# Retiming the expert-weight high/low splits between ScalarE and GpSimd in the software-pipelined job loop

A Trainium2 kernel in raw Bass, reviewed for correctness before it was run.

## The reference

~~~python
import numpy as np
import jax
import jax.numpy as jnp
def _softmax(x, axis=-1):
    return jax.nn.softmax(x, axis=axis)
def _gelu(x):
    return jax.nn.gelu(x, approximate=True)
def _silu(x):
    return jax.nn.silu(x)
def _sigmoid(x):
    return jax.nn.sigmoid(x)
def _layernorm(x, axis=-1, eps=1e-05):
    m = jnp.mean(x, axis=axis, keepdims=True)
    v = jnp.var(x, axis=axis, keepdims=True)
    return (x - m) / jnp.sqrt(v + eps)
def _scatter_add(tgt, idx, src, axis=0):
    return tgt.at[idx].add(src)
def _segment_sum(src, seg, n):
    return jax.ops.segment_sum(src, seg, n)
kernel_name = 'mk_audio_tower_d1_tok_audfeat512_r4_846b75'
def setup_inputs(seed: int=0):
    np.random.seed(seed)
    _w = jnp.asarray
    def _rec_inputs():
        import jax
        import jax.numpy as jnp
        _rk = jax.random.key(seed)
        x = -0.000392918 + 0.999932 * jax.random.normal(jax.random.fold_in(_rk, 1), (64, 125, 32), jnp.float32)
        return x
    x = _rec_inputs()
    def _L0_tok_setup():
        import jax, jax.numpy as jnp
        import numpy as np
        PATCH_LEN = 16
        STRIDE = 8
        IN_FEATS = 32
        D_MODEL = 128
        key = jax.random.key(seed)
        k1, k2, k3 = jax.random.split(key, 3)
        B, L, F = (128, 1024, IN_FEATS)
        x = jax.random.normal(k1, (B, L, F), dtype=jnp.float32)
        fan_in = IN_FEATS * PATCH_LEN
        bound = 1.0 / np.sqrt(fan_in)
        W = jax.random.uniform(k2, (D_MODEL, fan_in), dtype=jnp.float32, minval=-bound, maxval=bound)
        b = jax.random.uniform(k3, (D_MODEL,), dtype=jnp.float32, minval=-bound, maxval=bound)
        return {'x': x, 'W': W, 'b': b}
    _L0_tok_all = _L0_tok_setup()
    _L0_tok_in = {k: v for k, v in _L0_tok_all.items() if k in ('W', 'b')}
    del _L0_tok_all
    def _L0_attn_setup():
        import jax, jax.numpy as jnp
        import numpy as np
        NUM_HEAD = 8
        DIM_MODEL = 128
        DIM_HEAD = DIM_MODEL // NUM_HEAD
        LN_EPS = 1e-05
        key = jax.random.key(seed)
        ks = jax.random.split(key, 12)
        B, L, D = (4, 512, DIM_MODEL)
        s = 0.02
        return {'x': jax.random.normal(ks[0], (B, L, D), dtype=jnp.float32), 'Wq': jax.random.normal(ks[1], (D, D), dtype=jnp.float32) * s, 'bq': jnp.zeros((D,), dtype=jnp.float32), 'Wk': jax.random.normal(ks[2], (D, D), dtype=jnp.float32) * s, 'bk': jnp.zeros((D,), dtype=jnp.float32), 'Wv': jax.random.normal(ks[3], (D, D), dtype=jnp.float32) * s, 'bv': jnp.zeros((D,), dtype=jnp.float32), 'Wo': jax.random.normal(ks[4], (D, D), dtype=jnp.float32) * s, 'bo': jnp.zeros((D,), dtype=jnp.float32), 'gamma': jnp.ones((D,), dtype=jnp.float32), 'beta': jnp.zeros((D,), dtype=jnp.float32)}
    _L0_attn_all = _L0_attn_setup()
    _L0_attn_in = {k: v for k, v in _L0_attn_all.items() if k in ('Wq', 'bq', 'Wk', 'bk', 'Wv', 'bv', 'Wo', 'bo', 'gamma', 'beta')}
    del _L0_attn_all
    def _L0_ffn_setup():
        import jax, jax.numpy as jnp
        import numpy as np
        D_IN, D_HID, E, K = (128, 512, 10, 2)
        KS = (9, 1)
        def conv1d_same(x, w, b):
            y = jax.lax.conv_general_dilated(x, w, window_strides=(1,), padding='SAME', dimension_numbers=('NCH', 'OIH', 'NCH'))
            return y + b[None, :, None]
        key = jax.random.key(seed)
        ks = jax.random.split(key, 16)
        s = 0.02
        B, T = (2, 512)
        return {'x': jax.random.normal(ks[0], (B, T, D_IN), jnp.float32), 'rc_w1': jax.random.normal(ks[1], (D_IN, D_IN, 3), jnp.float32) * s, 'rc_b1': jnp.zeros((D_IN,), jnp.float32), 'rc_w2': jax.random.normal(ks[2], (E, D_IN, 3), jnp.float32) * s, 'rc_b2': jnp.zeros((E,), jnp.float32), 'sh_w1': jax.random.normal(ks[3], (D_HID, D_IN, KS[0]), jnp.float32) * s, 'sh_b1': jnp.zeros((D_HID,), jnp.float32), 'sh_w2': jax.random.normal(ks[4], (D_IN, D_HID, KS[1]), jnp.float32) * s, 'sh_b2': jnp.zeros((D_IN,), jnp.float32), 'e_w1': jax.random.normal(ks[5], (E, D_IN, D_HID), jnp.float32) * s, 'e_b1': jnp.zeros((E, D_HID), jnp.float32), 'e_w2': jax.random.normal(ks[6], (E, D_HID, D_IN), jnp.float32) * s, 'e_b2': jnp.zeros((E, D_IN), jnp.float32), 'ln_g': jnp.ones((D_IN,), jnp.float32), 'ln_b': jnp.zeros((D_IN,), jnp.float32)}
    _L0_ffn_all = _L0_ffn_setup()
    _L0_ffn_in = {k: v for k, v in _L0_ffn_all.items() if k in ('rc_w1', 'rc_b1', 'rc_w2', 'rc_b2', 'sh_w1', 'sh_b1', 'sh_w2', 'sh_b2', 'e_w1', 'e_b1', 'e_w2', 'e_b2', 'ln_g', 'ln_b')}
    del _L0_ffn_all
    return {'x': x, 'L0_tok_W': _L0_tok_in['W'], 'L0_tok_b': _L0_tok_in['b'], 'L0_attn_Wq': _L0_attn_in['Wq'], 'L0_attn_bq': _L0_attn_in['bq'], 'L0_attn_Wk': _L0_attn_in['Wk'], 'L0_attn_bk': _L0_attn_in['bk'], 'L0_attn_Wv': _L0_attn_in['Wv'], 'L0_attn_bv': _L0_attn_in['bv'], 'L0_attn_Wo': _L0_attn_in['Wo'], 'L0_attn_bo': _L0_attn_in['bo'], 'L0_attn_gamma': _L0_attn_in['gamma'], 'L0_attn_beta': _L0_attn_in['beta'], 'L0_ffn_rc_w1': _L0_ffn_in['rc_w1'], 'L0_ffn_rc_b1': _L0_ffn_in['rc_b1'], 'L0_ffn_rc_w2': _L0_ffn_in['rc_w2'], 'L0_ffn_rc_b2': _L0_ffn_in['rc_b2'], 'L0_ffn_sh_w1': _L0_ffn_in['sh_w1'], 'L0_ffn_sh_b1': _L0_ffn_in['sh_b1'], 'L0_ffn_sh_w2': _L0_ffn_in['sh_w2'], 'L0_ffn_sh_b2': _L0_ffn_in['sh_b2'], 'L0_ffn_e_w1': _L0_ffn_in['e_w1'], 'L0_ffn_e_b1': _L0_ffn_in['e_b1'], 'L0_ffn_e_w2': _L0_ffn_in['e_w2'], 'L0_ffn_e_b2': _L0_ffn_in['e_b2'], 'L0_ffn_ln_g': _L0_ffn_in['ln_g'], 'L0_ffn_ln_b': _L0_ffn_in['ln_b']}
def reference(x, L0_tok_W, L0_tok_b, L0_attn_Wq, L0_attn_bq, L0_attn_Wk, L0_attn_bk, L0_attn_Wv, L0_attn_bv, L0_attn_Wo, L0_attn_bo, L0_attn_gamma, L0_attn_beta, L0_ffn_rc_w1, L0_ffn_rc_b1, L0_ffn_rc_w2, L0_ffn_rc_b2, L0_ffn_sh_w1, L0_ffn_sh_b1, L0_ffn_sh_w2, L0_ffn_sh_b2, L0_ffn_e_w1, L0_ffn_e_b1, L0_ffn_e_w2, L0_ffn_e_b2, L0_ffn_ln_g, L0_ffn_ln_b):
    import jax
    import jax.numpy as jnp
    def _L0_tok_ref(x, W, b):
        import jax, jax.numpy as jnp
        import numpy as np
        PATCH_LEN = 16
        STRIDE = 8
        IN_FEATS = 32
        D_MODEL = 128
        B, L, F = x.shape
        num_patches = 1 + (L - PATCH_LEN) // STRIDE
        idx = jnp.arange(num_patches)[:, None] * STRIDE + jnp.arange(PATCH_LEN)[None, :]
        patches = x[:, idx, :]
        P = patches.reshape(B, num_patches, PATCH_LEN * F)
        return jnp.einsum('bnk,dk->bnd', P, W) + b
    def _L0_attn_ref(x, Wq, bq, Wk, bk, Wv, bv, Wo, bo, gamma, beta):
        import jax, jax.numpy as jnp
        import numpy as np
        NUM_HEAD = 8
        DIM_MODEL = 128
        DIM_HEAD = DIM_MODEL // NUM_HEAD
        LN_EPS = 1e-05
        B, L, D = x.shape
        H, dh = (NUM_HEAD, D // NUM_HEAD)
        Q = x @ Wq.T + bq
        K = x @ Wk.T + bk
        V = x @ Wv.T + bv
        Q = Q.reshape(B * H, L, dh)
        K = K.reshape(B * H, L, dh)
        V = V.reshape(B * H, L, dh)
        scale = dh ** (-0.5)
        attn = jax.nn.softmax(jnp.einsum('bqd,bkd->bqk', Q, K) * scale, axis=-1)
        context = jnp.einsum('bqk,bkd->bqd', attn, V)
        context = context.reshape(B, L, D)
        out = context @ Wo.T + bo
        out = out + x
        mu = jnp.mean(out, axis=-1, keepdims=True)
        var = jnp.mean(jnp.square(out - mu), axis=-1, keepdims=True)
        out = (out - mu) / jnp.sqrt(var + LN_EPS) * gamma + beta
        return out
    def _L0_ffn_ref(x, rc_w1, rc_b1, rc_w2, rc_b2, sh_w1, sh_b1, sh_w2, sh_b2, e_w1, e_b1, e_w2, e_b2, ln_g, ln_b):
        import jax, jax.numpy as jnp
        import numpy as np
        D_IN, D_HID, E, K = (128, 512, 10, 2)
        KS = (9, 1)
        def conv1d_same(x, w, b):
            y = jax.lax.conv_general_dilated(x, w, window_strides=(1,), padding='SAME', dimension_numbers=('NCH', 'OIH', 'NCH'))
            return y + b[None, :, None]
        B, T, d = x.shape
        residual = x
        xt = jnp.transpose(x, (0, 2, 1))
        rc = conv1d_same(xt, rc_w1, rc_b1)
        rc = jax.nn.gelu(rc, approximate=False)
        rc = conv1d_same(rc, rc_w2, rc_b2)
        logits = jnp.transpose(rc, (0, 2, 1)).reshape(-1, E)
        vals, idx = jax.lax.top_k(logits, K)
        gv = jax.nn.softmax(vals, axis=-1)
        N = logits.shape[0]
        gates = jnp.zeros((N, E), x.dtype).at[jnp.arange(N)[:, None], idx].set(gv)
        x2 = x.reshape(-1, d)
        h = jnp.einsum('nd,edh->enh', x2, e_w1) + e_b1[:, None, :]
        h = jax.nn.elu(h)
        eo = jnp.einsum('enh,ehd->end', h, e_w2) + e_b2[:, None, :]
        y = jnp.einsum('end,ne->nd', eo, gates).reshape(B, T, d)
        sh = conv1d_same(xt, sh_w1, sh_b1)
        sh = jax.nn.silu(sh)
        sh = conv1d_same(sh, sh_w2, sh_b2)
        sh = jnp.transpose(sh, (0, 2, 1))
        z = residual + y + sh
        mu = jnp.mean(z, axis=-1, keepdims=True)
        var = jnp.mean(jnp.square(z - mu), axis=-1, keepdims=True)
        return (z - mu) * jax.lax.rsqrt(var + 1e-05) * ln_g + ln_b
    h = _L0_tok_ref(x, L0_tok_W, L0_tok_b)
    h = h + _L0_attn_ref(_layernorm(h, axis=-1), L0_attn_Wq, L0_attn_bq, L0_attn_Wk, L0_attn_bk, L0_attn_Wv, L0_attn_bv, L0_attn_Wo, L0_attn_bo, L0_attn_gamma, L0_attn_beta)
    h = h + _L0_ffn_ref(_layernorm(h, axis=-1), L0_ffn_rc_w1, L0_ffn_rc_b1, L0_ffn_rc_w2, L0_ffn_rc_b2, L0_ffn_sh_w1, L0_ffn_sh_b1, L0_ffn_sh_w2, L0_ffn_sh_b2, L0_ffn_e_w1, L0_ffn_e_b1, L0_ffn_e_w2, L0_ffn_e_b2, L0_ffn_ln_g, L0_ffn_ln_b)
    return h
_drawn_inputs = setup_inputs
def setup_inputs(seed=0):
    import zlib
    import numpy as np
    out = dict(_drawn_inputs(seed))
    spreads = {'L0_attn_bq': (0.0, 0.8),
     'L0_attn_bk': (0.0, 0.8),
     'L0_attn_bv': (0.0, 0.8),
     'L0_attn_bo': (0.0, 0.1),
     'L0_attn_gamma': (1.0, 0.2),
     'L0_attn_beta': (0.0, 0.1),
     'L0_ffn_rc_b1': (0.0, 0.46),
     'L0_ffn_rc_b2': (0.0, 0.1),
     'L0_ffn_sh_b1': (0.0, 0.763),
     'L0_ffn_sh_b2': (0.0, 0.1),
     'L0_ffn_e_b1': (0.0, 0.719),
     'L0_ffn_e_b2': (0.0, 0.302),
     'L0_ffn_ln_g': (1.0, 0.2),
     'L0_ffn_ln_b': (0.0, 0.1)}
    factors = {'L0_attn_Wq': 8.0, 'L0_attn_Wk': 8.0, 'L0_attn_Wv': 6.325, 'L0_attn_Wo': 5.605}
    for name, (base, spread) in spreads.items():
        noise = np.random.default_rng([zlib.crc32(name.encode()), seed]).standard_normal(out[name].shape)
        drawn = base * np.exp(spread * noise) if base else spread * noise
        out[name] = jnp.asarray(drawn.astype(out[name].dtype))
    for name, factor in factors.items():
        out[name] = (out[name] * factor).astype(out[name].dtype)
    return out
~~~

## The kernel before

This version passed the check below.

Parts that the change does not touch are left out, as marked.

~~~python
from collections import namedtuple
from contextlib import ExitStack
import numpy as np
import concourse.bass as bass
from concourse import mybir
F32 = mybir.dt.float32
F32R = mybir.dt.float32r
ALU = mybir.AluOpType
ACT = mybir.ActivationFunctionType
AX = mybir.AxisListType
P = 128
B, LX, FEATS = 64, 125, 32
STRIDE, PATCH = 8, 16
T = 1 + (LX - PATCH) // STRIDE
N = B * T
NT = N // P
D = 128
KP = PATCH * FEATS // P
JX = 2 * (T - 1) + KP
H, DH = 8, 16
R = H * T
EPS = 1e-5
NEG = -1e30
E, DHID = 10, 512
HC = DHID // P
KSH, KRC = 9, 3
HALVES = [(0, 512), (512, N)]
X_PARTS = [2, 4, NT]
TILES = [range(0, 4), range(4, NT)]
TILE_RANGE = [slice(0, 4), slice(4, NT)]
G4 = 4
NG = B // G4
C_BQ, C_BK, C_BV, C_RC1 = range(4)
C_SH1 = 4
C_E1 = C_SH1 + HC
C_SH2 = C_E1 + E * HC
C_E2 = C_SH2 + 1
C_N = C_E2 + E
R_TOK, R_BO, R_GAMMA, R_BETA, R_RC2, R_LNG, R_LNB = range(7)
R_N = 7
KQ = H + 3 * DH
VCOLS = 32 + DH
HW = N // 2
FHALVES = [(0, HW), (HW, N)]
END_TILES = [range(0, HW // P), range(HW // P, NT)]
NC1 = 2
Job = namedtuple("Job", "expert chunk")
JOBS = [Job(e, c) for e in [None] + list(range(E)) for c in range(HC)]
NJ = len(JOBS)
NU = E + 1
OUT0 = 4
NHID, NTT = 5, 3
NRAW, NWE, NGB = 4, 3, 3
LAG = 4
END_LAG = LAG
ACT_TILES = 2
LX_JOB, GT_STEP = 1, 3
NET = 4
CTX_PARTS = [(0, 32), (32, 48), (48, B)]
QKV_BANK = [(4, 5), (6, 7), (0, 1)]
def last_job(e):
    return HC * (e + 2) - 1
SPLITS = {0: [(1, 0), (1, 1)], 1: [(2, 0), (2, 1)]}
for _e in range(NWE, E):
    SPLITS[last_job(_e - NWE) + LAG + 1] = [(_e, 0)]
    SPLITS[last_job(_e - NWE) + LAG + 3] = [(_e, 1)]
GATES = {last_job(_e - NGB) + END_LAG + 1: _e for _e in range(NGB, E)}
def dve_low(j):
    return j % 2 == 1
def lows(j, dve):
    return sum(dve_low(n) == dve for n in range(j + 1))
def ending(step):
    u, c = divmod(step - END_LAG, HC)
    return u if u >= 0 and c == HC - 1 else None
def conv_pieces(taps, half):
    lo, hi = FHALVES[half]
    mid = taps // 2
    out = []
    for tap in [mid] + [k for k in range(taps) if k != mid]:
        d = (tap - mid) * B
        a, b = max(lo, -d), min(hi, N - d)
        if a < b:
            out.append((tap, a, b, a + d))
    return out
def build(nc, xT, wtok, wqkvo, wrc1, wrc2, wsh1, wsh2, we1, we2, cols, rows, qmask, kmask, ident, tri, out):
    with ExitStack() as ctx:
        def sb(name, shape, dt=F32, scope=ctx):
            return scope.enter_context(nc.sbuf_tensor(name, shape, dt))
        sems = {}
        def S(name):
            if name not in sems:
                sems[name] = ctx.enter_context(nc.semaphore(name))
            return sems[name]
        xT_s = sb("xT_s", [P, 2, JX // 2, B])
        wtok_s = sb("wtok_s", [P, KP, D])
        wqkvo_s = sb("wqkvo_s", [P, 4, D])
        wrc2_s = sb("wrc2_s", [P, KRC, E])
        wrc1_s = sb("wrc1_s", [P, KRC, D])
        wrc1_h = sb("wrc1_h", [P, KRC, D], F32R)
        wrc1_l = sb("wrc1_l", [P, KRC, D], F32R)
        raw = sb("raw", [P, KSH * DHID])
        wsh1_h = sb("wsh1_h", [P, KSH, DHID], F32R)
        wsh1_l = sb("wsh1_l", [P, KSH, DHID], F32R)
        wsh2_s = sb("wsh2_s", [P, HC, D])
        wsh2_h = sb("wsh2_h", [P, HC, D], F32R)
        wsh2_l = sb("wsh2_l", [P, HC, D], F32R)
        cols_s = sb("cols_s", [P, C_N])
        hcol = sb("hcol", [P, HC])
        rows_s = sb("rows_s", [P, R_N, D])
        ident_s = sb("ident_s", [P, P])
        tri_s = sb("tri_s", [P, E, E])
        rawr = raw[:].rearrange("p (s n) -> p s n", n=KSH * DHID // NRAW)[:, :, 0:2 * DHID]
        raw9 = raw[:].rearrange("p (k n) -> p k n", k=KSH)
        h = sb("h", [P, NT, D])
        x1 = sb("x1", [P, NT, D])
        x1bo = sb("x1bo", [P, NT, D])
        hbeta = sb("hbeta", [P, NT, D])
        xnT = sb("xnT", [P, N])
        cT = sb("cT", [P, T, B])
        xh = sb("xh", [P, N], F32R)
        xl = sb("xl", [P, N], F32R)
        gatesT = cT[0:E].rearrange("e l b -> e (l b)")
        o, on, rT, h2 = x1bo, x1, xnT, h
        zT = x1bo[:].rearrange("p i d -> p (i d)")
        yt = [t[:].rearrange("p i d -> p (i d)") for t in (x1, hbeta)]
        spare = xT_s[:].rearrange("p a j b -> p (a j b)")
        cx = spare[:, 0:2 * N].rearrange("p (l k b) -> p l k b", k=2, b=B)
        x3 = spare[:, 0:NT * D].rearrange("p (i d) -> p i d", d=D)
        z = spare[:, NT * D:2 * NT * D].rearrange("p (i d) -> p i d", d=D)
        stats = sb("stats", [P, 4, NT, 6])
        mv = sb("mv", [P, 4, NT, 2])
        veps = sb("veps", [P, 4, NT])
        rstd = sb("rstd", [P, 4, NT])
        nmr = sb("nmr", [P, 4, NT])
        mhalf = sb("mhalf", [P, NT])
        b2c = sb("b2c", [P, E])
        mx = sb("mx", [R, B])
        nmx = sb("nmx", [R, B], F32R)
        ones_f = sb("ones_f", [R, B])
        ones_r = sb("ones_r", [R, B], F32R)
        qm_f = sb("qm_f", [H, R])
        km_f = sb("km_f", [H, R])
        att = ExitStack()
        QR = sb("QR", [KQ + 1, R, B], F32R, att)
        KR = sb("KR", [KQ + 1, R, B], F32R, att)
        qk = sb("qk", [P, 4, N], F32R, att)
        vT = sb("vT", [P, N], F32, att)
        VR = sb("VR", [P, VCOLS, B], F32, att)
        ET = qk[:].bitcast(F32).rearrange("p n (j r) -> p n j r", r=R)[:, :, 0:G4]
        att.close()
        ctx_rows = ExitStack()
        CR = sb("CR", [DH, R * 2, B], F32, ctx_rows)
        ctx_rows.close()
        CR4 = CR[:].rearrange("e (r k) b -> e r k b", k=2)
        WE_h = sb("WE_h", [P, NWE, 2 * DHID], F32R)
        WE_l = sb("WE_l", [P, NWE, 2 * DHID], F32R)
        Gb = sb("Gb", [P, NGB, N])
        rr = sb("rr", [P, 2, N])
        ex = sb("ex", [P, 2, N])
        tt = sb("tt", [P, NTT, N])
        hh = sb("hh", [P, NHID, 2, NC1 + HW], F32R)
        hl = sb("hl", [P, NHID, 2, NC1 + HW], F32R)
        L = sb("L", [P, NT, E])
        m1 = sb("m1", [P, NT])
        Ld = sb("Ld", [P, NT, E])
        Lx = sb("Lx", [P, NT, E])
        gt, eq = (Gb[:, k, 0:NT * E * E].rearrange("p (i e f) -> p i e f", i=NT, e=E) for k in range(2))
        rank = sb("rank", [P, NT, E])
        gates = sb("gates", [P, NT, E])
        den = sb("den", [P, NT])
        v_dram = nc.dram_tensor("v_feat", (D, N), F32, kind="Internal").ap()
        qk_dram = nc.dram_tensor("qk_feat", (4, D, N), F32, kind="Internal").ap()
        g_dram = nc.dram_tensor("gates_feat", (E, N), F32, kind="Internal").ap()
        psum = ctx.enter_context(nc.psum_tensor("psum", [P, 8, 512], F32))
        ps = [psum[:, i, :] for i in range(8)]
        block = ctx.enter_context(nc.Block())
        def halves(ap):
            return ap.rearrange("p (h n) -> p h n", h=2)
        def pre_activations(j):
            return psum[:, 2 * (j % 2):2 * (j % 2) + 2, 0:HW]
        def tiles3(ap, n):
            return ap[:, 0:n * D].rearrange("p (i d) -> p i d", d=D)
        def tile_list(t):
            return [t[:, i, :] for i in range(NT)]
        def bank_tiles(banks, groups):
            return [ps[b][:, (i - g[0]) * D:(i - g[0] + 1) * D] for b, g in zip(banks, groups) for i in g]
        h_t, x1_t, x3_t, on_t, h2_t, z_t = (tile_list(t) for t in (h, x1, x3, on, h2, z))
        o_ps = bank_tiles((0, 1), TILES)
        z_ps = bank_tiles((0, 1), END_TILES)
        def ln_tiles(n, k):
            return (END_TILES if n == 3 else TILES)[k]
        def tile_range(n, k):
            return slice(ln_tiles(n, k)[0], ln_tiles(n, k)[-1] + 1)
        def gather_chunk(queue, k, c):
            bs = slice(*CTX_PARTS[k])
            queue.dma_start(spare[c * DH:(c + 1) * DH, 0:2 * N].rearrange("p (n b) -> p n b", b=B)[:, :, bs],
                            CR[:, 2 * c * T:2 * (c + 1) * T, bs]).then_inc(S(f"c_in{k}"), 16)
        @block.sync
        def _(sp):
            for dst, src in ((qm_f, qmask), (km_f, kmask)):
                sp.dma_start(dst[:], src).then_inc(S("ld_mask"), 16)
            for k, tiles in enumerate(X_PARTS):
                a = 2 * X_PARTS[k - 1] + 1 if k else 0
                b = 2 * tiles + 1
                sp.dma_start(xT_s[:, :, a:b], xT[:, :, a:b]).then_inc(S(f"ld_x{k}"), 16)
                if k == 0:
                    sp.dma_start(wtok_s[:], wtok).then_inc(S("ld_tok"), 16)
            for dst, src in ((rows_s, rows), (ident_s, ident), (cols_s, cols), (tri_s, tri)):
                sp.dma_start(dst[:], src).then_inc(S("ld_cst"), 16)
            sp.dma_start(wqkvo_s[:], wqkvo).then_inc(S("ld_qkvo"), 16)
            for k in range(3):
                sp.dma_start(raw9[:, 3 * k:3 * k + 3, :], wsh1[:, 3 * k:3 * k + 3, :]).then_inc(S("ld_sh1"), 16)
            sp.dma_start(wsh2_s[:], wsh2).then_inc(S("ld_sh2"), 16)
            sp.dma_start(wrc1_s[:], wrc1).then_inc(S("ld_rc"), 16)
            sp.dma_start(wrc2_s[:], wrc2).then_inc(S("ld_rc"), 16)
            for low in range(2):
                for hf, (lo, hi) in enumerate(HALVES):
                    for m in range(2):
                        n = 2 * m + low
                        sp.wait_ge(S("qkl_done" if low else "qkh_done"), 2 * hf + m + 1)
                        sp.dma_start(qk_dram[n][:, lo:hi], qk[:, n, lo:hi].bitcast(F32)).then_inc(S(f"qk_out{n}"), 16)
            for dst, k, n in ((QR, 0, 0), (QR, 1, 0), (KR, 0, 2), (KR, 2, 2), (QR, 2, 1), (KR, 1, 3)):
                sp.wait_ge(S(f"qk_out{n}"), 32)
                a = H + k * DH
                sp.dma_start(dst[a:a + DH].bitcast(F32).rearrange("e (c l) b -> e c (l b)", c=H),
                             qk_dram[n].rearrange("(c e) n -> e c n", e=DH)).then_inc(S("rows_in"), 16)
            sp.wait_ge(S("v_done"), 2)
            sp.dma_start(v_dram, vT[:]).then_inc(S("v_out"), 16)
            sp.wait_ge(S("ones_done"), 1)
            sp.dma_start(KR[KQ:KQ + 1, :, :].bitcast(F32), ones_r[:].bitcast(F32)).then_inc(S("ones_in"), 16)
            sp.wait_ge(S("v_out"), 16)
            sp.wait_ge(S("pool_cst"), 3)
            for c in range(H):
                sp.dma_start(VR[c * T:(c + 1) * T, 0:DH, :],
                             v_dram[c * DH:(c + 1) * DH, :].rearrange("e (l b) -> l e b", b=B)).then_inc(S("v_in"), 16)
            for k in range(2):
                sp.wait_ge(S("nmx_done"), k + 1)
                bs = slice(k * B // 2, (k + 1) * B // 2)
                sp.dma_start(QR[KQ:KQ + 1, :, bs].bitcast(F32), nmx[:, bs].bitcast(F32)).then_inc(S(f"mrow_in{k}"), 16)
            def load_expert(e):
                if e >= NRAW:
                    sp.wait_ge(S("we_l_done"), 2 * (e - NRAW + 1))
                    sp.wait_ge(S("we_h_done"), 2 * (e - NRAW + 1))
                sp.dma_start(rawr[:, e % NRAW, 0:DHID], we1[:, e, :]).then_inc(S(f"ld_e{e % NRAW}"), 16)
                sp.dma_start(rawr[:, e % NRAW, DHID:2 * DHID], we2[:, e].rearrange("p c d -> p (c d)")).then_inc(S(f"ld_e{e % NRAW}"), 16)
            sp.wait_ge(S("sh1_split"), 1)
            for e in range(NRAW):
                load_expert(e)
            for k, (_, b1) in enumerate(CTX_PARTS):
                sp.wait_ge(S("num_done"), b1 // G4)
                sp.wait_ge(S("den_done"), b1 // G4)
                for c in range(0, H, 2 if k == len(CTX_PARTS) - 1 else 1):
                    gather_chunk(sp, k, c)
            for e in range(NRAW, E):
                load_expert(e)
            for i in range(NT):
                sp.wait_ge(S("out_done"), i + 1)
                sp.dma_start(out[:, 2 * i:2 * i + 2, :].rearrange("b t d -> t b d"), z[:, i, :]).then_inc(S("stored"), 16)
            sp.wait_ge(S("stored"), 16 * NT)
        @block.gpsimd
        def _(pool):
            pool.memset(mhalf[:], -0.5).then_inc(S("pool_cst"), 1)
            pool.memset(VR[:], 1.0).then_inc(S("pool_cst"), 1)
            pool.memset(ones_f[:], 1.0).then_inc(S("pool_cst"), 1)
            pool.wait_ge(S("pool_cst"), 3)
            def inv_std(n, k):
                pool.wait_ge(S("var_done"), 2 * n + k + 1)
                sl = tile_range(n, k)
                pool.tensor_tensor(rstd[:, n, sl], veps[:, n, sl], mhalf[:, sl], ALU.pow).then_inc(S("rstd_done"), 1)
            for k in range(2):
                inv_std(0, k)
            pool.wait_ge(S("x1_act"), 2 * ACT_TILES)
            pool.wait_ge(S("x1_dve"), NT - 2 * ACT_TILES)
            pool.wait_ge(S("ld_cst"), 16 * 4)
            pool.tensor_tensor(x1bo[:], x1[:], rows_s[:, R_BO:R_BO + 1, :].broadcast_to([P, NT, D]), ALU.add).then_inc(S("x1bo_done"), 1)
            pool.tensor_tensor(hbeta[:], h[:], rows_s[:, R_BETA:R_BETA + 1, :].broadcast_to([P, NT, D]), ALU.add).then_inc(S("hbeta_done"), 1)
            for k in range(3):
                pool.wait_ge(S("w_h_done"), k + 1)
                ins = pool.tensor_tensor(wsh1_l[:, 3 * k:3 * k + 3, :], raw9[:, 3 * k:3 * k + 3, :], wsh1_h[:, 3 * k:3 * k + 3, :], ALU.subtract)
            ins.then_inc(S("sh1_split"), 1)
            pool.wait_ge(S("w_h_done"), 5)
            pool.tensor_tensor(wsh2_l[:], wsh2_s[:], wsh2_h[:], ALU.subtract).then_inc(S("sh2_split"), 1)
            pool.tensor_tensor(wrc1_l[:], wrc1_s[:], wrc1_h[:], ALU.subtract).then_inc(S("rc_split"), 1)
            for n in (1, 2):
                for k in range(2):
                    inv_std(n, k)
            def low(j):
                pool.wait_ge(S("hh_done"), j + 1)
                pool.tensor_tensor(hl[:, j % NHID, :, NC1:], halves(tt[:, j % NTT, :]), hh[:, j % NHID, :, NC1:], ALU.subtract)\
                    .then_inc(S("hl_pool"), 1)
            def split_low(e, m):
                pool.wait_ge(S("we_h_done"), 2 * e + m + 1)
                sl = slice(m * DHID, (m + 1) * DHID)
                pool.tensor_tensor(WE_l[:, e % NWE, sl], rawr[:, e % NRAW, sl], WE_h[:, e % NWE, sl], ALU.subtract)\
                    .then_inc(S("we_l_done"), 1)
            def accumulate(u):
                pool.wait_ge(S("yt_done"), u + 1)
                if u:
                    pool.wait_ge(S("z_add"), u)
                pool.tensor_tensor(zT, zT, yt[u % 2], ALU.add).then_inc(S("z_add"), 1)
            for m in range(2):
                split_low(0, m)
            pool.wait_ge(S("z_zero"), 1)
            for step in range(NJ + END_LAG):
                if step < NJ and not dve_low(step):
                    low(step)
                for e, m in SPLITS.get(step, ()):
                    split_low(e, m)
                u = ending(step)
                if u is not None and u < NU - 1:
                    accumulate(u)
            for k in range(2):
                inv_std(3, k)
        @block.tensor
        def _(pe):
            mm = nc.tensor.matmul
            pe.wait_ge(S("ld_tok"), 16)
            for hf in range(2):
                for i in TILES[hf]:
                    for k, tiles in enumerate(X_PARTS):
                        if i == (X_PARTS[k - 1] if k else 0):
                            pe.wait_ge(S(f"ld_x{k}"), 16)
                    col = (i - TILES[hf][0]) * D
                    for k in range(KP):
                        a = 2 * i + k // 2
                        ins = mm(ps[hf][:, col:col + D], xT_s[:, k % 2, a:a + 2, :], wtok_s[:, k, :],
                                 start=(k == 0), stop=(k == KP - 1))
                ins.then_inc(S("tok_mm"), 1)
            def transposes(src, done, banks, tag):
                for hf in range(2):
                    pe.wait_ge(S(done + "_act"), ACT_TILES * (hf + 1))
                    pe.wait_ge(S(done + "_dve"), TILES[hf][-1] + 1 - ACT_TILES * (hf + 1))
                    for i in TILES[hf]:
                        col = (i - TILES[hf][0]) * P
                        ins = nc.tensor.transpose(ps[banks[hf]][:, col:col + P], src[:, i, :], ident_s[:])
                    ins.then_inc(S(tag), 1)
            pe.wait_ge(S("ld_cst"), 16 * 4)
            transposes(x1, "x1", (2, 3), "x1T_mm")
            pe.wait_ge(S("ld_qkvo"), 16)
            for n, hf in [(0, 0), (1, 0), (0, 1), (1, 1), (2, 0), (2, 1)]:
                lo, hi = HALVES[hf]
                pe.wait_ge(S("x1T_done"), hf + 1)
                mm(ps[QKV_BANK[n][hf]][:, 0:hi - lo], wqkvo_s[:, n, :], xnT[:, lo:hi], start=True, stop=True).then_inc(S("qkv_mm"), 1)
            def group(bank, st, sm, g):
                for j in range(G4):
                    b = g * G4 + j
                    q_ap, k_ap = QR[0:KQ + sm, :, b], KR[0:KQ + sm, :, b]
                    ins = mm(ps[bank][0:R, j * R:(j + 1) * R], k_ap if sm else q_ap, q_ap if sm else k_ap,
                             start=True, stop=True)
                ins.then_inc(S(st), 1)
            pe.wait_ge(S("rows_in"), 16 * 6)
            pe.wait_ge(S("mask_done"), 2)
            pe.wait_ge(S("v_done"), 2)
            for g in range(NG):
                if g >= 4:
                    pe.wait_ge(S("mx_done"), g - 3)
                group(g % 4, "s_mm", False, g)
            def context(g):
                pe.wait_ge(S("exp_done"), g + 1)
                if g >= 4:
                    pe.wait_ge(S("num_done"), g - 3)
                    pe.wait_ge(S("den_done"), g - 3)
                for j in range(G4):
                    ins = mm(ps[4 + g % 4][0:VCOLS, j * R:(j + 1) * R], VR[:, :, g * G4 + j], ET[:, g % NET, j, :],
                             start=True, stop=True)
                ins.then_inc(S("ctx_mm"), 1)
            def residual(bank, src, tiles):
                mm(ps[bank][:, 0:len(tiles) * D], ident_s[:], src[:, tiles[0]:tiles[-1] + 1, :], start=True, stop=False)
            pe.wait_ge(S("v_in"), 16 * H)
            pe.wait_ge(S("ones_in"), 16)
            pe.wait_ge(S("mx_done"), NG)
            for g in range(NG):
                pe.wait_ge(S(f"mrow_in{g * 2 // NG}"), 16)
                if g >= 4:
                    pe.wait_ge(S("exp_done"), g - 3)
                group(g % 4, "st_mm", True, g)
                if g:
                    context(g - 1)
            context(NG - 1)
            pe.wait_ge(S("x1bo_done"), 1)
            for hf in range(2):
                residual(hf, x1bo, TILES[hf])
            for hf in range(2):
                pe.wait_ge(S("c_done"), hf + 1)
                for i in TILES[hf]:
                    ins = mm(o_ps[i], cT[:, 2 * i:2 * i + 2, :].rearrange("p l b -> p (l b)"), wqkvo_s[:, 3, :],
                             start=False, stop=(i == TILES[hf][-1]))
                ins.then_inc(S("o_mm"), 1)
            transposes(x3, "x3", (2, 3), "x3T_mm")
            def three(o_ap, w_h, w_l, x_h, x_l, first, last):
                mm(o_ap, w_h, x_h, start=first, stop=False)
                mm(o_ap, w_h, x_l, start=False, stop=False)
                return mm(o_ap, w_l, x_h, start=False, stop=last)
            def conv(bank, hf, w_h, w_l, taps):
                lo, _ = FHALVES[hf]
                pieces = conv_pieces(taps, hf)
                for n, (tap, a, b, src) in enumerate(pieces):
                    ins = three(ps[bank][:, a - lo:b - lo], w_h(tap), w_l(tap), xh[:, src:src + b - a], xl[:, src:src + b - a],
                                n == 0, n == len(pieces) - 1)
                return ins
            def up(j):
                e, c = JOBS[j]
                if j >= 2:
                    pe.wait_ge(S("a2_done"), j - 1)
                if e is not None and c == 0:
                    pe.wait_ge(S("we_l_done"), 2 * e + 1)
                cs = slice(c * P, (c + 1) * P)
                for hf, (lo, hi) in enumerate(FHALVES):
                    bank = 2 * (j % 2) + hf
                    if e is None:
                        ins = conv(bank, hf, lambda k: wsh1_h[:, k, cs], lambda k: wsh1_l[:, k, cs], KSH)
                    else:
                        ins = three(ps[bank][:, 0:HW], WE_h[:, e % NWE, cs], WE_l[:, e % NWE, cs],
                                    xh[:, lo:hi], xl[:, lo:hi], True, True)
                ins.then_inc(S("up_mm"), 1)
            def down(j):
                u, c = divmod(j, HC)
                e = JOBS[j].expert
                if dve_low(j):
                    pe.wait_ge(S("hl_dve"), lows(j, True))
                else:
                    pe.wait_ge(S("hl_pool"), lows(j, False))
                if c == 0 and u == 1:
                    pe.wait_ge(S("gT_done"), 2)
                if c == 0 and u >= 2:
                    pe.wait_ge(S("yt_done"), u - 1)
                if e is not None and c == 0:
                    pe.wait_ge(S("we_l_done"), 2 * e + 2)
                if e is None:
                    a, w_h, w_l = NC1, wsh2_h[:, c, :], wsh2_l[:, c, :]
                else:
                    sl = slice(DHID + c * P, DHID + (c + 1) * P)
                    a, w_h, w_l = 0, WE_h[:, e % NWE, sl], WE_l[:, e % NWE, sl]
                for hf in range(2):
                    ins = three(ps[OUT0 + 2 * (u % 2) + hf][:, 0:NC1 + HW - a], w_h, w_l,
                                hh[:, j % NHID, hf, a:], hl[:, j % NHID, hf, a:], c == 0, c == HC - 1)
                ins.then_inc(S("down_mm"), 1)
            pe.wait_ge(S("ld_rc"), 32)
            pe.wait_ge(S("rc_split"), 1)
            for hf in range(2):
                pe.wait_ge(S("xl_done"), hf + 1)
                conv(6 + hf, hf, lambda k: wrc1_h[:, k, :], lambda k: wrc1_l[:, k, :], KRC).then_inc(S("rc1_mm"), 1)
            pe.wait_ge(S("sh1_split"), 1)
            pe.wait_ge(S("sh2_split"), 1)
            pe.wait_ge(S("z_zero"), 3)
            for step in range(NJ + LAG):
                if step < NJ:
                    up(step)
                if step == 0:
                    pe.wait_ge(S("gelu_done"), 2)
                    for i in range(NT):
                        o_ap = ps[7][:, i * E:(i + 1) * E]
                        a = i * P
                        mm(o_ap, rT[:, a:a + P], wrc2_s[:, 1, :], start=(i == 0), stop=False)
                        for tap, d in ((2, B), (0, -B)):
                            whole = 0 <= a + d and a + d + P <= N
                            if whole:
                                ins = mm(o_ap, rT[:, a + d:a + d + P], wrc2_s[:, tap, :], start=False, stop=(i == NT - 1))
                            elif d < 0:
                                ins = mm(ps[7][B:P, i * E:(i + 1) * E], rT[:, 0:B], wrc2_s[:, tap, :], start=False, stop=False)
                            else:
                                ins = mm(ps[7][0:B, i * E:(i + 1) * E], rT[:, N - B:N], wrc2_s[:, tap, :], start=False, stop=False)
                    ins.then_inc(S("L_mm"), 1)
                if step == GT_STEP:
                    pe.wait_ge(S("gates_done"), 1)
                    for hf in range(2):
                        for i in TILES[hf]:
                            col = (i - TILES[hf][0]) * P
                            ins = nc.tensor.transpose(ps[6 + hf][0:E, col:col + P], gates[:, i, :], ident_s[:])
                        ins.then_inc(S("gT_mm"), 1)
                if step >= LAG:
                    down(step - LAG)
                if step == NJ:
                    pe.wait_ge(S("a2_done"), NJ - 1)
                    for k in range(2):
                        residual(k, x3, END_TILES[k])
            for k in range(2):
                pe.wait_ge(S("z_add"), NU + k)
                for i in END_TILES[k]:
                    ins = mm(z_ps[i], zT[:, i * P:(i + 1) * P], ident_s[:], start=False, stop=(i == END_TILES[k][-1]))
                ins.then_inc(S("z_mm"), 1)
        @block.scalar
        def _(act):
            A = nc.scalar.activation
            act.wait_ge(S("ld_mask"), 32)
            A(KR[0:H], km_f[:].rearrange("h (r o) -> h r o", o=1).broadcast_to([H, R, B]), ACT.Copy).then_inc(S("mask_done"), 1)
            act.wait_ge(S("pool_cst"), 3)
            A(ones_r[:], ones_f[:], ACT.Copy).then_inc(S("ones_done"), 1)
            act.wait_ge(S("ld_cst"), 16 * 4)
            A(hcol[:], cols_s[:, C_SH1:C_SH1 + HC], ACT.Copy, scale=0.5).then_inc(S("hcol_done"), 1)
            def normalise(n, dst, src, hf, tag):
                act.wait_ge(S("nmr_done"), 2 * n + hf + 1)
                for i in TILES[hf][:None if n == 1 else ACT_TILES]:
                    A(dst[i], src[i], ACT.Identity, bias=nmr[:, n, i:i + 1], scale=rstd[:, n, i:i + 1]).then_inc(S(tag), 1)
            for hf in range(2):
                normalise(0, x1_t, h_t, hf, "x1_act")
            for hf, (lo, hi) in enumerate(HALVES):
                act.wait_ge(S("x1T_mm"), hf + 1)
                A(xnT[:, lo:hi], ps[2 + hf][:, 0:hi - lo], ACT.Copy).then_inc(S("x1T_done"), 1)
            for hf, (lo, hi) in enumerate(HALVES):
                for n in range(2):
                    act.wait_ge(S("qkv_mm"), 2 * hf + n + 1)
                    A(qk[:, 2 * n, lo:hi], ps[QKV_BANK[n][hf]][:, 0:hi - lo], ACT.Identity,
                      bias=cols_s[:, C_BQ + n:C_BQ + n + 1]).then_inc(S("qkh_done"), 1)
            for hf, (lo, hi) in enumerate(HALVES):
                act.wait_ge(S("qkv_mm"), 4 + hf + 1)
                A(vT[:, lo:hi], ps[QKV_BANK[2][hf]][:, 0:hi - lo], ACT.Identity,
# ... lines 508 to 554 left out
            for j, (e, c) in enumerate(JOBS):
# ... lines 556 to 570 left out
                if j == GT_STEP + 2:
                    act.wait_ge(S("g_out"), 16)
                    for e in range(NGB):
                        load_gates(e)
                for e, m in SPLITS.get(j, ()):
                    split_high(e, m)
                if j in GATES:
# ... lines 578 to 580 left out
        def _(dve):
            V = nc.vector
# ... lines 583 to 750 left out
            V.memset(hl[:, :, :, 0:NC1].bitcast(F32), 0.0).then_inc(S("z_zero"), 1)
            for step in range(NJ + END_LAG):
                if step < NJ:
                    activate(step)
                if 1 <= step <= NJ and dve_low(step - 1):
                    low(step - 1)
                if step < NJ:
                    high(step)
                if step == LX_JOB - 1:
                    router_a()
                if step == LX_JOB:
                    router_b()
                if step == 0:
                    link(V.tensor_tensor(h2[:], h2[:], bc(R_LNB).broadcast_to([P, NT, D]), ALU.add))
                if step == GT_STEP:
                    for hf, (lo, hi) in enumerate(HALVES):
                        dve.wait_ge(S("gT_mm"), hf + 1)
                        V.tensor_copy(gatesT[:, lo:hi], ps[6 + hf][0:E, 0:hi - lo]).then_inc(S("gT_done"), 1)
                if ending(step) is not None:
                    unit_end(ending(step))
            for k in range(2):
                dve.wait_ge(S("z_mm"), k + 1)
# ... lines 773 to 783 left out
def kernel(**inputs):
# ... lines 785 to 819 left out
    for name, v in laid.items():
        v = _np.ascontiguousarray(v)
        arrays[name] = v
        args.append(nc.dram_tensor(name, v.shape, _mybir.dt.from_np(v.dtype), kind="ExternalInput").ap())
    args.append(nc.dram_tensor("out", (B, T, D), F32, kind="ExternalOutput").ap())
# ... lines 825 to 828 left out
~~~

## The change

The kernel splits each expert's fp32 weights into a float32r high part, written by ScalarE, and a remainder, written by GpSimd, so that three matmuls recover near-fp32 accuracy. The change moves the high splits of experts 1 and 2 one job later on ScalarE, which leaves its first job free of extra work. GpSimd now looks one step ahead in the `SPLITS` table. Its low splits for experts 1 and 2 keep their steps, and those for later experts fall on odd steps, where GpSimd has no activation remainder to compute.

~~~diff
--- before.py
+++ after.py
@@ -59,9 +59,9 @@
 CTX_PARTS = [(0, 32), (32, 48), (48, B)]
 QKV_BANK = [(4, 5), (6, 7), (0, 1)]
 def last_job(e):
     return HC * (e + 2) - 1
-SPLITS = {0: [(1, 0), (1, 1)], 1: [(2, 0), (2, 1)]}
+SPLITS = {1: [(1, 0), (1, 1)], 2: [(2, 0), (2, 1)]}
 for _e in range(NWE, E):
     SPLITS[last_job(_e - NWE) + LAG + 1] = [(_e, 0)]
     SPLITS[last_job(_e - NWE) + LAG + 3] = [(_e, 1)]
 GATES = {last_job(_e - NGB) + END_LAG + 1: _e for _e in range(NGB, E)}
@@ -303,9 +303,9 @@
             pool.wait_ge(S("z_zero"), 1)
             for step in range(NJ + END_LAG):
                 if step < NJ and not dve_low(step):
                     low(step)
-                for e, m in SPLITS.get(step, ()):
+                for e, m in SPLITS.get(step + 1, ()):
                     split_low(e, m)
                 u = ending(step)
                 if u is not None and u < NU - 1:
                     accumulate(u)
~~~

## The check

The check is the build for the chip, then a run in the instruction-level simulator with its race detector on. The run must end, and the outputs must be finite and agree with the reference within bounds. The ways it can end:

A. it passes
B. a data race: two accesses to the same memory (SBUF, PSUM or DRAM) that nothing orders, a PSUM bank conflict among them
C. a semaphore race: a wait that different increments can meet, or an increment or clear that is not ordered with a wait and can change what the wait sees
D. deadlock or hang: instructions wait on each other for ever, whether the build finds the cycle, the simulator stops, or the run times out
E. NaN or inf turns up in an output or on the way
F. wrong values: finite, but they differ from the reference by more than the check allows
G. a read of memory that was never written or still holds another tile's data, or an access out of bounds
H. the build refuses the kernel: no space, an operand or instruction that the hardware rules do not allow, or a check of the builder such as low-precision accumulation
I. the chip stops the program with an error

## The review, before the run

**Coverage of the table.** `last_job(e) = 4(e+2)-1`, so for e = 3..9 the keys are 4e and 4e+2, that is 12, 14, … 36, 38. The early keys are now 1 and 2. ScalarE walks j = 0..43 and meets all of them. GpSimd walks steps 0..47 and looks up 1..48, so it also meets all of them; key 0 no longer exists, so nothing is skipped. Both engines visit (1,0), (1,1), (2,0), (2,1), (3,0)… in the same order. `we_h_done >= 2e+m+1` and `we_l_done` therefore count as before, each with one producing engine.

**Deadlock (the main suspicion).** GpSimd at step s now waits for a split that ScalarE issues in job s+1.
- Job s+1 needs `up(s+1)`. That needs `a2_done >= s` and, by PE program order, `down(s-4)`; job s+1 itself also needs DVE through `activate(s-1)`.
- `tt` has 3 slots, so `activate(s-1)` should need the remainder of job s-4. `down(s-4)` needs the same remainder. GpSimd passed that point four steps earlier, or it is a DVE job.
- Step 0: `low(0)` is issued before the wait. Job 1 needs `up(1)`, which has no `a2_done` wait, plus the router work fed by `L_mm`.
- Step 1: the wait needs job 2, hence `a2_done >= 1`. GpSimd's `low(2)` is first needed at about `activate(5)`.
- Step 11: (3,0) needs job 12, hence DVE through `activate(10)` and PE through `down(7)`, whose remainder is DVE's. `low(12)` cannot start before job 12's activation anyway.

**Accumulate order.** `ending(step)` is set at 7, 11, 15, …. At 11, 15, … 35 the low split now precedes `accumulate(u)`. `yt` has two buffers, so `unit_end(3)` at DVE step 19 should be the first to need `accumulate(1)` from GpSimd step 11. That step waits only for job 12, so there are about seven steps of slack. Memory is disjoint: `WE_l`, `WE_h`, `raw` against `zT`, `yt`. `accumulate` keeps its own `yt_done` and `z_add` waits.

**WE_h / WE_l reuse.** Slot e % 3 is rewritten after expert e-3's last `down`. ScalarE's jobs for e ≥ 3 have not moved: job `last_job+LAG+1` follows an `up_mm` that PE issues after that `down`. GpSimd's only needed order is `pool.wait_ge(S("we_h_done"), 2 * e + m + 1)`, which carries ScalarE's order over. Moving the call earlier in GpSimd's stream cannot make the write earlier than the high split.

**Readers.** `up` waits `we_l_done >= 2e+1` and `down` waits `2e+2`. Expert 1 is first used at `up(8)`, expert 2 at `up(12)`, expert 3 at `up(16)`. The splits arrive around jobs 1, 2, and 12/14.

**raw reload.** `load_expert(e)` waits for both `we_l_done` and `we_h_done` at `2*(e-NRAW+1)`, so neither reader can lose its source. Later high splits only delay the reload.

**Aliased space.** `WE_h` and `WE_l` lie where `QR` and `CR` were. The writes for experts 1 and 2 move later on ScalarE, so any guard ahead of the loop still holds. GpSimd follows through `we_h_done`.

**Lost implied order.** `we_l_done >= 7` no longer implies `low(12)` or `accumulate(1)`. Its visible waiters, PE `up`/`down` and the reload, read neither; PE uses `hl_pool` and `z_add` for those.

**Numerics, shapes, space.** The same instructions run with the same operands. No allocation, bank or dtype changes.

**Least trusted place.** The omitted ScalarE job body: if job s+1 waited on something GpSimd does after step s, the lookahead would close a cycle. The visible slot counts (`rr`, `ex` two; `tt` three; `hh` five) give no reason for such a wait.

A 93%, B 2%, C 0.5%, D 3%, E 0.2%, F 0.5%, G 0.4%, H 0.2%, I 0.2%.
Forecast: A.

## The result

The version passed the check.

## An earlier try

An earlier version of this change read memory that it had not written, or went out of bounds:

~~~text
RuntimeError: Attempt to read data for sbuf tensor WE_l (id: 52) accessed memory that's potentially conflicting with
  - QR (line 88, 
~~~

From that version to this one:

~~~diff
--- before.py
+++ after.py
@@ -54,19 +54,19 @@
 LAG = 4
 END_LAG = LAG
 ACT_TILES = 2
 LX_JOB, GT_STEP = 1, 3
 NET = 4
 CTX_PARTS = [(0, 32), (32, 48), (48, B)]
 QKV_BANK = [(4, 5), (6, 7), (0, 1)]
 def last_job(e):
     return HC * (e + 2) - 1
-SPLITS = {0: [(1, 0), (1, 1)], 1: [(2, 0), (2, 1)]}
+SPLITS = {1: [(1, 0), (1, 1)], 2: [(2, 0), (2, 1)]}
 for _e in range(NWE, E):
     SPLITS[last_job(_e - NWE) + LAG + 1] = [(_e, 0)]
     SPLITS[last_job(_e - NWE) + LAG + 3] = [(_e, 1)]
 GATES = {last_job(_e - NGB) + END_LAG + 1: _e for _e in range(NGB, E)}
 def dve_low(j):
     return j % 2 == 1
 def lows(j, dve):
     return sum(dve_low(n) == dve for n in range(j + 1))
 def ending(step):
~~~

## Which parts matter

Each of these was run through the same check:

- the change without its part at lines 63 to 63 (from `SPLITS = {0: [(1, 0), (1, 1)], 1: [(2, 0), (2, 1)]}`) of the kernel before: read memory that it had not written, or went out of bounds ("RuntimeError: Attempt to read data for sbuf tensor WE_l (id: 52) accessed memory that's potentially conflicting with /   - QR (line 88, ")
- the change without its part at lines 307 to 307 (from `for e, m in SPLITS.get(step, ()):`) of the kernel before: passed the check

## Why

**Table and lookup together.** GpSimd now reads `SPLITS.get(step + 1, ())` with steps 0 to 47, so it looks up keys 1 to 48. The early table is `{1: [(1, 0), (1, 1)], 2: [(2, 0), (2, 1)]}` and the later keys run from 12 to 38. Every entry is met once, in the order in which ScalarE meets them.

The runs cover all four combinations of the two edits. Old keys with the old lookup passed. New keys with the old lookup passed. New keys with the new lookup passed. Only old keys with the new lookup failed, and that was the earlier try.

**The small slip.** With key 0 in the table and the lookup starting at 1, `split_low(1, 0)` and `split_low(1, 1)` are never issued. The semaphore does not show this, because `we_l_done` counts splits and does not name experts. Expert 0 gives two increments before the loop, and (2, 0) gives the third.

In `up(8)`, the first job of expert 1, PE waits for `2 * e + 1`, which is 3. That wait passes, and the matmul reads `WE_l` slot 1, since `e % NWE` is 1. Nothing has written that slot: its next writer is expert 4, whose high split ScalarE issues at job 16.

The message fits: `Attempt to read data for sbuf tensor WE_l (id: 52) accessed memory that's potentially conflicting with` … `QR`. `att.close()` releases `QR` before `WE_l` is allocated, so `WE_l` can lie on its bytes. The message as printed does not name the reading instruction; `up(8)` is found by counting. Later waits would also fall short. Expert 2's `up(12)` waits for 5, and the fifth increment would be that of (3, 0), whose high split belongs to ScalarE's job 12, which itself needs `up(12)`. Over the whole loop expert 9's `up` waits for 19 where the code holds only 18. No such hang was run.

**Write after the high split.** `pool.wait_ge(S("we_h_done"), 2 * e + m + 1)` guards each low split. GpSimd's earlier visit therefore cannot subtract before ScalarE has written the high part. This wait is one reason why both lookups pass once the keys start at 1.

**Lookahead and deadlock.** In code order GpSimd issues `low(step)`, then the split, then `accumulate`. At step 11 it waits in `split_low(3, 0)` for ScalarE's job 12. Job 12 needs `up(12)`, which in PE order comes after `down(7)`, whose remainder comes from DVE. GpSimd's `low(6)` lies behind it already, so the visible waits form no cycle. An `accumulate(1)` or a `low` that job 12 needed after that point would close one. The passing run shows that the left-out lines contain no such wait.

**Slot reuse.** Expert e takes the slot of expert e-3. ScalarE's keys for e ≥ 3 did not move, and the job `last_job(e-3) + LAG + 1` corresponds to an `up` that PE issues after that expert's last `down`. The wait that ties ScalarE to this `up` is in left-out lines; the race detector reported nothing.

**What the runs do not settle.** They do not show whether the retiming saves time. They also do not show how many further steps of lookahead would fit before a cycle appears.

## On a chip

A pass in the simulator does not show whether the retiming is faster: the Trainium skill's SBUF page says that a DVE instruction with two SBUF inputs and a GpSimd instruction that reads SBUF hold each other off, and the moved low splits are such GpSimd reads. No chip run of this version is shown.

## The review in hindsight

The forecast was right. The step that decided it was "GpSimd walks steps 0..47 and looks up 1..48, so it also meets all of them; key 0 no longer exists, so nothing is skipped". The runs show that this pairing of table and lookup is a sensitive point: with key 0 kept, the same lookup failed.

The review closed that point in one sentence and did not say what a skipped key would do. Counting on would have shown that `we_l_done` still reaches 3 from expert 2's split, so the consequence is an unwritten read in `up` and not a stall there.

It named the omitted ScalarE job body as least trusted and gave deadlock 3% against 0.4% for an unwritten read. The reasoning about job s+1 against GpSimd step s was sound and the run bore it out. The remark on `raw` and the aliased space also holds, and the tool's naming of `QR` confirms the aliasing for `WE_l`.

## What to carry to other kernels

When two engines walk one schedule table and one of them gets an offset lookup, list the keys each loop meets, the first and last above all; a key below the shifted range is dropped silently. A counting semaphore does not tell which piece of work raised it, so a dropped item can be covered by the next one's increment and let a reader reach a slot nobody wrote. Then check, for each step, that what the looked-ahead work waits for needs nothing later in the waiting engine's own stream.
